# A change to a kernel

A Trainium2 kernel in Tile for eight cores. Each change is traced through the code before it is run; then its result is given, and at the end why.

## The reference

~~~python
import numpy as np
import jax
import jax.numpy as jnp
def _softmax(x, axis=-1):
    return jax.nn.softmax(x, axis=axis)
def _gelu(x):
    return jax.nn.gelu(x, approximate=True)
def _silu(x):
    return jax.nn.silu(x)
def _sigmoid(x):
    return jax.nn.sigmoid(x)
def _layernorm(x, axis=-1, eps=1e-05):
    m = jnp.mean(x, axis=axis, keepdims=True)
    v = jnp.var(x, axis=axis, keepdims=True)
    return (x - m) / jnp.sqrt(v + eps)
def _scatter_add(tgt, idx, src, axis=0):
    return tgt.at[idx].add(src)
def _segment_sum(src, seg, n):
    return jax.ops.segment_sum(src, seg, n)
kernel_name = 'mk_adaln_ffn_d1_seqx_r4_7113fd'
def setup_float32(seed: int=0):
    np.random.seed(seed)
    _w = jnp.asarray
    def _rec_inputs():
        import jax
        import jax.numpy as jnp
        _rk = jax.random.key(0)
        x = -0.000125 + 0.9999 * jax.random.normal(jax.random.fold_in(_rk, 1), (128, 64, 256), jnp.float32)
        _lenS = 64 - jax.random.randint(jax.random.fold_in(_rk, 7), (128,), 0, max(1, 64 // 4) + 1, jnp.int32)
        _lenS2 = 64 - jax.random.randint(jax.random.fold_in(_rk, 8), (128,), 0, max(1, 64 // 4) + 1, jnp.int32)
        cond_1024 = -0.00493535 + 1.00056 * jax.random.normal(jax.random.fold_in(_rk, 11), (128, 256), jnp.float32)
        return (x, cond_1024)
    x, cond_1024 = _rec_inputs()
    def _L0_cond_setup():
        import jax, jax.numpy as jnp
        import numpy as np
        import math
        N, T, D, H = (64, 128, 256, 256)
        key = jax.random.key(0)
        k1, k2, k3, k4 = jax.random.split(key, 4)
        x = jax.random.normal(k1, (N, T, D), dtype=jnp.float32)
        h0 = jax.random.normal(k2, (N, H), dtype=jnp.float32)
        Wx = jax.random.normal(k3, (D, H), dtype=jnp.float32) / math.sqrt(D)
        Wh = jax.random.normal(k4, (H, H), dtype=jnp.float32) / math.sqrt(H)
        b = jnp.zeros((H,), dtype=jnp.float32)
        return {'x': x, 'h0': h0, 'Wx': Wx, 'Wh': Wh, 'b': b}
    _L0_cond_all = _L0_cond_setup()
    _L0_cond_in = {k: v for k, v in _L0_cond_all.items() if k in ('Wx', 'Wh', 'b')}
    del _L0_cond_all
    def _L0_ffn_setup():
        import jax, jax.numpy as jnp
        import numpy as np
        B, S, D, E = (2, 512, 256, 8)
        key = jax.random.key(0)
        ks = jax.random.split(key, 5)
        x = jax.random.normal(ks[0], (B, S, D), dtype=jnp.float32)
        router_w = jax.random.normal(ks[1], (E, D), dtype=jnp.float32) * 0.02
        router_b = jnp.zeros((E,), dtype=jnp.float32)
        expert_w = jax.random.normal(ks[2], (E, D, D), dtype=jnp.float32) * 0.02
        expert_b = jnp.zeros((E, D), dtype=jnp.float32)
        return {'x': x, 'router_w': router_w, 'router_b': router_b, 'expert_w': expert_w, 'expert_b': expert_b}
    _L0_ffn_all = _L0_ffn_setup()
    _L0_ffn_in = {k: v for k, v in _L0_ffn_all.items() if k in ('router_w', 'router_b', 'expert_w', 'expert_b')}
    del _L0_ffn_all
    return {'x': x, 'cond_1024': cond_1024, 'L0_cond_Wx': _L0_cond_in['Wx'], 'L0_cond_Wh': _L0_cond_in['Wh'], 'L0_cond_b': _L0_cond_in['b'], 'L0_ffn_router_w': _L0_ffn_in['router_w'], 'L0_ffn_router_b': _L0_ffn_in['router_b'], 'L0_ffn_expert_w': _L0_ffn_in['expert_w'], 'L0_ffn_expert_b': _L0_ffn_in['expert_b']}
def reference_float32(x, cond_1024, L0_cond_Wx, L0_cond_Wh, L0_cond_b, L0_ffn_router_w, L0_ffn_router_b, L0_ffn_expert_w, L0_ffn_expert_b):
    import jax
    import jax.numpy as jnp
    def _L0_cond_ref(x, h0, Wx, Wh, b):
        import jax, jax.numpy as jnp
        import numpy as np
        import math
        N, T, D, H = (64, 128, 256, 256)
        xW = jnp.einsum('ntd,dh->nth', x, Wx) + b
        def step(prev_h, xw_t):
            next_h = jnp.tanh(prev_h @ Wh + xw_t)
            return (next_h, next_h)
        _, hs = jax.lax.scan(step, h0, jnp.swapaxes(xW, 0, 1))
        return jnp.swapaxes(hs, 0, 1)
    def _L0_ffn_ref(x, router_w, router_b, expert_w, expert_b):
        import jax, jax.numpy as jnp
        import numpy as np
        B, S, D, E = (2, 512, 256, 8)
        logits = jnp.einsum('bsd,ed->bse', x, router_w) + router_b
        probs = jax.nn.softmax(logits, axis=-1)
        weights = jnp.max(probs, axis=-1)
        top1 = jnp.argmax(probs, axis=-1)
        y_all = jnp.einsum('bsd,eod->bseo', x, expert_w) + expert_b
        y = jnp.take_along_axis(y_all, top1[:, :, None, None], axis=2)[:, :, 0, :]
        out = y * weights[:, :, None]
        return out
    x = x + _L0_ffn_ref(_L0_cond_ref(x, cond_1024, L0_cond_Wx, L0_cond_Wh, L0_cond_b), L0_ffn_router_w, L0_ffn_router_b, L0_ffn_expert_w, L0_ffn_expert_b)
    return x
_drawn_inputs = setup_float32
def setup_float32(seed=0):
    import zlib
    import numpy as np
    out = dict(_drawn_inputs(seed))
    spreads = {'L0_cond_b': (0.0, 0.426),
     'L0_ffn_router_b': (0.0, 0.286),
     'L0_ffn_expert_b': (0.0, 0.457)}
    factors = {'cond_1024': 7.126}
    for name, (base, spread) in spreads.items():
        noise = np.random.default_rng([zlib.crc32(name.encode()), seed]).standard_normal(out[name].shape)
        drawn = base * np.exp(spread * noise) if base else spread * noise
        out[name] = jnp.asarray(drawn.astype(out[name].dtype))
    for name, factor in factors.items():
        out[name] = (out[name] * factor).astype(out[name].dtype)
    return out
def setup_inputs():
    return {k: jnp.asarray(v).astype(jnp.bfloat16) for k, v in setup_float32(0).items()}
def reference(**inputs):
    out = reference_float32(**{k: v.astype(jnp.float32) for k, v in inputs.items()})
    return jax.tree.map(lambda v: v.astype(jnp.bfloat16), out)
~~~

## The kernel

This version passes the check below.

~~~python
from contextlib import ExitStack
import concourse.bass as bass
import concourse.tile as tile
from concourse import mybir
from concourse.libnrt import get_dma_mask_from_physical, logical_to_physical_core_id, PhysicalAddress
from concourse.masks import make_identity
BF = mybir.dt.bfloat16
F32 = mybir.dt.float32
U32 = mybir.dt.uint32
AF = mybir.ActivationFunctionType
ALU = mybir.AluOpType
ET = mybir.EngineType
N, T, D, E = 16, 64, 256, 8
TB = 8
NB = T // TB
def input_shard_spec():
    ax = ("core_a", "core_b", "hbm")
    return {"x": (ax, None, None), "cond_1024": (ax, None)}
def kernel(tc, ins, outs):
    nc = tc.nc
    x, h0 = ins["x"], ins["cond_1024"]
    Wx, Wh, bvec = ins["L0_cond_Wx"], ins["L0_cond_Wh"], ins["L0_cond_b"]
    rw, rb = ins["L0_ffn_router_w"], ins["L0_ffn_router_b"]
    ew, eb = ins["L0_ffn_expert_w"], ins["L0_ffn_expert_b"]
    out = outs[0]
    with ExitStack() as st:
        cpool = st.enter_context(tc.sbuf_pool(name="const", bufs=1))
        wpool = st.enter_context(tc.sbuf_pool(name="work", bufs=2))
        mpool = st.enter_context(tc.sbuf_pool(name="mask", bufs=4))
        pacc = st.enter_context(tc.psum_pool(name="pacc", bufs=2))
        pmo = st.enter_context(tc.psum_pool(name="pmo", bufs=2))
        pmk = st.enter_context(tc.psum_pool(name="pmk", bufs=1))
        pms = st.enter_context(tc.psum_pool(name="pms", bufs=1))
        xs = cpool.tile([128, NB, D], BF, name="xs")
        xv = x.rearrange("n (b t) d -> b t n d", t=TB)
        wh = cpool.tile([128, 2, 256], BF, name="wh")
        wx = cpool.tile([128, 2, 256], BF, name="wx")
        h0s = cpool.tile([128, D], BF, name="h0s")
        brow = cpool.tile([128, 256], BF, name="brow")
        rrow = cpool.tile([128, E], BF, name="rrow")
        ebp = cpool.tile([128, D], BF, name="ebp")
        rws = cpool.tile([128, D], BF, name="rws")
        ews = [cpool.tile([128, 2, D], BF, name=f"ews{e}") for e in range(E)]
        ones = cpool.tile([128, 128], BF, name="ones")
        ident = cpool.tile([128, 128], BF, name="ident")
        iota = cpool.tile([128, E], F32, name="iota")
        warm = cpool.tile([1, 8], F32, name="warm")
        oh = [cpool.tile([128, 128], BF, name=f"oh{i}") for i in range(2)]
        make_identity(nc, ident[:])
        nc.vector.memset(h0s[:], 0.0)
        nc.vector.memset(brow[:], 0.0)
        nc.vector.memset(rrow[:], 0.0)
        nc.vector.memset(ones[:], 0.0)
        nc.vector.memset(ones[0:1, :], 1.0)
        nc.vector.memset(warm[:], 0.0)
        nc.vector.memset(rws[:], 0.0)
        nc.vector.memset(ebp[:], 0.0)
        for o in oh:
            nc.vector.memset(o[:], 0.0)
        nc.gpsimd.iota(iota[:], pattern=[[1, E]], base=0, channel_multiplier=0,
                       allow_small_or_imprecise_dtypes=True)
        def load_x(eng, b):
            eng.dma_start(out=xs[:, b, :], in_=xv[b])
        load_x(nc.sync, 0)
        nc.scalar.dma_start(out=h0s[0:N, :], in_=h0[:, :])
        nc.sync.dma_start(out=wx[:], in_=Wx.rearrange("(k p) h -> p k h", p=128))
        nc.scalar.dma_start(out=wh[:], in_=Wh.rearrange("(k p) h -> p k h", p=128))
        nc.sync.dma_start(out=brow[0:1, :], in_=bvec.rearrange("(o h) -> o h", o=1))
        load_x(nc.sync, 1)
        nc.sync.dma_start(out=rws[0:E, :], in_=rw[:, :])
        nc.sync.dma_start(out=rrow[0:1, :], in_=rb.rearrange("(o h) -> o h", o=1))
        nc.sync.dma_start(out=ebp[0:E, :], in_=eb[:, :])
        for e in range(E):
            nc.sync.dma_start(out=ews[e][:], in_=ew[e].rearrange("(c p) d -> p c d", p=128))
            if e % 2 == 1:
                load_x(nc.sync, 2 + e // 2)
        load_x(nc.sync, 6)
        load_x(nc.sync, 7)
        nc.scalar.activation(out=warm[:], in_=warm[:], func=AF.Tanh)
        hT = [cpool.tile([128, 2, 128], BF, name=f"hT{b}") for b in range(NB)]
        h0T = cpool.tile([128, 2, N], BF, name="h0T")
        xT = [cpool.tile([128, 2, 128], BF, name=f"xT{b}") for b in range(2)]
        ewT = [cpool.tile([128, 2, D], BF, name=f"ewT{e}") for e in range(E)]
        rwT = cpool.tile([128, 2, E], BF, name="rwT")
        mine = [cpool.tile([128, D], BF, name=f"mine{b}") for b in range(NB)]
        stage = nc.dram_tensor("stage", [8 * N, T, D], BF)
        sv = stage[:, :, :].rearrange("(r n) (b t) d -> b r t n d", n=N, t=TB)
        acc = {}
        def XT(b):
            def f():
                p = pms.tile([128, 2, 128], BF, name="misc")
                for k in range(2):
                    nc.tensor.transpose(p[:, k, :], xs[:, b, k * 128:(k + 1) * 128], ident[:])
                nc.vector.tensor_copy(xT[b % 2][:], p[:])
            return f
        def XP(b, m):
            def f():
                a = acc[b, m] = pacc.tile([128, 128], F32, name=f"acc{m}")
                for k in range(2):
                    nc.tensor.matmul(a[:], wx[:, k, m * 128:(m + 1) * 128], xT[b % 2][:, k, :],
                                     start=(k == 0), stop=False, skip_group_check=True)
                nc.tensor.matmul(a[:], brow[:, m * 128:(m + 1) * 128], ones[:],
                                 start=False, stop=False, skip_group_check=True)
            return f
        def WT(e):
            def f():
                p = pmk.tile([128, 2, 256], BF, name="mk")
                for k in range(2):
                    for c in range(2):
                        nc.tensor.transpose(p[:, k, c * 128:(c + 1) * 128],
                                            ews[e][:, c, k * 128:(k + 1) * 128], ident[:])
                nc.vector.tensor_copy(ewT[e][:], p[:])
            return f
        def WR():
            p = pms.tile([128, 2, 128], BF, name="misc")
            for k in range(2):
                nc.tensor.transpose(p[:, k, :], rws[:, k * 128:(k + 1) * 128], ident[:])
            nc.vector.tensor_copy(rwT[:], p[:, :, 0:E])
        S = {}
        def LG(b):
            def f():
                p = pms.tile([128, E], F32, name="misc")
                for k in range(2):
                    nc.tensor.matmul(p[:], hT[b][:, k, :], rwT[:, k, :], start=(k == 0), stop=False)
                nc.tensor.matmul(p[:], ones[:], rrow[:], start=False, stop=True)
                l = wpool.tile([128, E], F32, name="l")
                v8 = wpool.tile([128, 8], F32, name="v8")
                i8 = wpool.tile([128, 8], U32, name="i8")
                i1 = wpool.tile([128, 1], F32, name="i1")
                ex = wpool.tile([128, E], F32, name="ex")
                nc.vector.tensor_copy(l[:], p[:])
                nc.vector.max(out=v8[:], in_=l[:])
                nc.vector.max_index(out=i8[:], in_max=v8[:], in_values=l[:])
                nc.vector.tensor_copy(i1[:], i8[:, 0:1])
                nc.vector.tensor_scalar(oh[b % 2][:, 0:E], iota[:], i1[:], None, op0=ALU.is_equal)
                nc.vector.tensor_scalar(ex[:], v8[:], v8[:, 0:1], None, op0=ALU.subtract)
                S[b, "ex"] = ex
            return f
        def EX(b):
            def f():
                ss = wpool.tile([128, 1], F32, name="ss")
                w = wpool.tile([128, 1], F32, name="w")
                ex = S[b, "ex"]
                nc.scalar.activation(out=ex[:], in_=ex[:], func=AF.Exp, accum_out=ss[:])
                nc.vector.reciprocal(w[:], ss[:])
                S[b, "w"] = w
            return f
        def K(b, q):
            def f():
                mk = pmk.tile([128, 2, 128], F32, name="mk")
                for j in range(2):
                    e = 2 * q + j
                    nc.tensor.matmul(mk[:, j, :], oh[b % 2][:, e:e + 1].to_broadcast([128, 128]), ident[:],
                                     start=True, stop=True, skip_group_check=True)
                ms = mpool.tile([128, 2, 128], BF, name="ms")
                nc.scalar.copy(out=ms[:], in_=mk[:])
                mh = mpool.tile([128, 2, 2, 128], BF, name="mh")
                nc.vector.tensor_tensor(
                    out=mh[:],
                    in0=hT[b][:].unsqueeze(2).to_broadcast([128, 2, 2, 128]),
                    in1=ms[:].unsqueeze(1).to_broadcast([128, 2, 2, 128]), op=ALU.mult)
                for j in range(2):
                    S[b, "mh", 2 * q + j] = (mh, j)
            return f
        def OT(b):
            def f():
                p = pms.tile([128, 128], F32, name="misc")
                nc.tensor.matmul(p[:], oh[b % 2][:], ident[:], start=True, stop=True)
                o = wpool.tile([128, 128], BF, name="ohT")
                nc.vector.tensor_copy(o[:], p[:])
                S[b, "ohT"] = o
            return f
        def M(b, i):
            def f():
                if i == 0:
                    S[b, "mo"] = pmo.tile([128, D], F32, name="mo")
                mo = S[b, "mo"]
                if i < 16:
                    e, k = i // 2, i % 2
                    mh, j = S[b, "mh", e]
                    nc.tensor.matmul(mo[:], mh[:, k, j, :], ewT[e][:, k, :], start=(i == 0), stop=False)
                else:
                    nc.tensor.matmul(mo[:], S[b, "ohT"][:], ebp[:], start=False, stop=True)
            return f
        def EP(b):
            def f():
                nc.vector.scalar_tensor_tensor(out=mine[b][:], in0=S[b, "mo"][:], scalar=S[b, "w"][:],
                                               in1=xs[:, b, :], op0=ALU.mult, op1=ALU.add)
            return f
        def Ms(b, lo, hi):
            return [M(b, i) for i in range(lo, hi)] if b >= 0 else []
        def sched(b):
            s = [[] for _ in range(TB)]
            p, pp = b - 1, b - 2
            if b == 0:
                s[0] += [XT(1), WR]
                for e in range(E):
                    s[min(7, e)] += [WT(e)]
                s[3] += [XP(1, 0)]
                s[4] += [XP(1, 1)]
                return s
            nx = b + 1 < NB
            s[0] += [LG(p)]
            if nx:
                s[1] += [XT(b + 1)]
                s[5] += [XP(b + 1, 0)]
                s[6] += [XP(b + 1, 1)]
            if pp >= 0:
                s[0] += Ms(pp, 3, 5)
                s[1] += Ms(pp, 5, 7)
                s[2] += Ms(pp, 7, 10)
                s[3] += Ms(pp, 10, 12)
                s[4] += Ms(pp, 12, 15)
                s[5] += Ms(pp, 15, 17)
                s[6] += [EP(pp)]
            s[3] += [K(p, 0), EX(p)]
            s[4] += [K(p, 1)]
            s[5] += [K(p, 2)]
            s[6] += [K(p, 3)]
            s[7] += [OT(p)] + Ms(p, 0, 3)
            return s
        groups = [list(range(8))]
        ov = out.rearrange("(r n) (b t) d -> b t n r d", n=N, t=TB)
        def send(b):
            for arm in tc.SwitchCoreId(engines=[ET.Pool, ET.SP], n=128):
                rank = arm.logical % 8
                base = arm.logical - rank
                phys = lambda r: logical_to_physical_core_id(base + r, arm.node_id_4)
                if rank == 0:
                    cc.wait_entry_barrier(synchronizes=[])
                    tot = sum(get_dma_mask_from_physical(phys(r), arm.pa.phys).bit_count() for r in range(1, 8))
                    nc.sync.dma_start(out=ov[b, :, :, 0, :], in_=mine[b][:])
                    cc.wait_inc(cc.sems[b], tot, acquire=[stage[:, b * TB:(b + 1) * TB, :]])
                    nc.sync.dma_start(out=out[N:, b * TB:(b + 1) * TB, :], in_=stage[N:, b * TB:(b + 1) * TB, :])
                else:
                    dst = phys(0)
                    mask = get_dma_mask_from_physical(arm.pa.phys, dst)
                    tgt = PhysicalAddress.from_phys(dst, node_id=arm.node_id_4)
                    cc.remote_dma(sv[b, rank], mine[b][:], remote_sem=cc.sems[b],
                                  pid=tgt.pnc, routing_id=tgt.rid, dma_engine_mask=mask)
        with tc.collective(replica_groups=groups, shared_outs=[stage[:, :, :]], sems=NB) as cc:
            with tc.manual_schedule(engines={ET.PE, ET.Activation, ET.DVE}):
                p = pms.tile([128, 2, 128], BF, name="misc")
                for k in range(2):
                    nc.tensor.transpose(p[:, k, :], h0s[:, k * 128:(k + 1) * 128], ident[:])
                nc.vector.tensor_copy(h0T[:], p[:, :, 0:N])
                XT(0)()
                XP(0, 0)()
                XP(0, 1)()
                for b in range(NB):
                    side = sched(b)
                    for t in range(TB):
                        if t == 0:
                            src = (lambda k: h0T[:, k, :]) if b == 0 else (lambda k: hT[b - 1][:, k, 112:128])
                        else:
                            src = lambda k: hT[b][:, k, (t - 1) * N:t * N]
                        sl = slice(t * N, (t + 1) * N)
                        for m in range(2):
                            for k in range(2):
                                nc.tensor.matmul(acc[b, m][:, sl], wh[:, k, m * 128:(m + 1) * 128], src(k),
                                                 start=False, stop=False, skip_group_check=True)
                            nc.scalar.activation(out=hT[b][:, m, sl], in_=acc[b, m][:, sl], func=AF.Tanh)
                        for f in side[t]:
                            f()
                    if b >= 2:
                        send(b - 2)
                b = NB - 1
                LG(b)()
                for f in Ms(b - 1, 3, 17):
                    f()
                EP(b - 1)()
                send(b - 1)
                for q in range(4):
                    K(b, q)()
                OT(b)()
                EX(b)()
                for f in Ms(b, 0, 17):
                    f()
                EP(b)()
                send(b)
~~~

## The check

Each version is built for the chip and then run in the instruction-level simulator with its race detector on. The run must end, and the outputs must be finite and agree with the reference within bounds. A version can fail by a data race, a semaphore race, a deadlock, NaN or inf, wrong values, a read of memory that it has not written, or a refusal by the build. The simulator fills memory that was never written with NaN and refuses most reads of bytes that still belong to an earlier tile. Tile gives a tile its slot at its first write; tiles of one tag take their slots in the order in which the code first writes them, while other ready work may be reordered; a deadlock over slots is found when the kernel is built.

## Change 1, to the kernel above

~~~diff
--- before.py
+++ after.py
@@ -43,39 +43,45 @@
         ews = [cpool.tile([128, 2, D], BF, name=f"ews{e}") for e in range(E)]
         ones = cpool.tile([128, 128], BF, name="ones")
         ident = cpool.tile([128, 128], BF, name="ident")
+        zer = cpool.tile([128, 512], BF, name="zer")
         iota = cpool.tile([128, E], F32, name="iota")
+        iotap = cpool.tile([128, 1], F32, name="iotap")
+        iota8 = cpool.tile([128, E, 128], BF, name="iota8")
+        bcol = cpool.tile([128, 2], F32, name="bcol")
         warm = cpool.tile([1, 8], F32, name="warm")
-        oh = [cpool.tile([128, 128], BF, name=f"oh{i}") for i in range(2)]
-        make_identity(nc, ident[:])
+        nc.gpsimd.dma_start(out=xs[:, 0, :], in_=xv[0])
         nc.vector.memset(h0s[:], 0.0)
+        nc.vector.memset(zer[:], 0.0)
         nc.vector.memset(brow[:], 0.0)
+        nc.vector.memset(warm[:], 0.0)
         nc.vector.memset(rrow[:], 0.0)
+        nc.vector.memset(rws[:], 0.0)
         nc.vector.memset(ones[:], 0.0)
         nc.vector.memset(ones[0:1, :], 1.0)
-        nc.vector.memset(warm[:], 0.0)
-        nc.vector.memset(rws[:], 0.0)
         nc.vector.memset(ebp[:], 0.0)
-        for o in oh:
-            nc.vector.memset(o[:], 0.0)
+        make_identity(nc, ident[:])
         nc.gpsimd.iota(iota[:], pattern=[[1, E]], base=0, channel_multiplier=0,
+                       allow_small_or_imprecise_dtypes=True)
+        nc.gpsimd.iota(iotap[:], pattern=[[0, 1]], base=0, channel_multiplier=1,
+                       allow_small_or_imprecise_dtypes=True)
+        nc.gpsimd.iota(iota8[:], pattern=[[1, E], [0, 128]], base=0, channel_multiplier=0,
                        allow_small_or_imprecise_dtypes=True)
         def load_x(eng, b):
             eng.dma_start(out=xs[:, b, :], in_=xv[b])
-        load_x(nc.sync, 0)
-        nc.scalar.dma_start(out=h0s[0:N, :], in_=h0[:, :])
         nc.sync.dma_start(out=wx[:], in_=Wx.rearrange("(k p) h -> p k h", p=128))
+        nc.sync.dma_start(out=h0s[0:N, :], in_=h0[:, :])
         nc.scalar.dma_start(out=wh[:], in_=Wh.rearrange("(k p) h -> p k h", p=128))
         nc.sync.dma_start(out=brow[0:1, :], in_=bvec.rearrange("(o h) -> o h", o=1))
         load_x(nc.sync, 1)
         nc.sync.dma_start(out=rws[0:E, :], in_=rw[:, :])
         nc.sync.dma_start(out=rrow[0:1, :], in_=rb.rearrange("(o h) -> o h", o=1))
-        nc.sync.dma_start(out=ebp[0:E, :], in_=eb[:, :])
         for e in range(E):
             nc.sync.dma_start(out=ews[e][:], in_=ew[e].rearrange("(c p) d -> p c d", p=128))
-            if e % 2 == 1:
-                load_x(nc.sync, 2 + e // 2)
-        load_x(nc.sync, 6)
-        load_x(nc.sync, 7)
+            if e == 3:
+                load_x(nc.sync, 2)
+        nc.sync.dma_start(out=ebp[0:E, :], in_=eb[:, :])
+        for b in range(3, NB):
+            load_x(nc.sync, b)
         nc.scalar.activation(out=warm[:], in_=warm[:], func=AF.Tanh)
         hT = [cpool.tile([128, 2, 128], BF, name=f"hT{b}") for b in range(NB)]
         h0T = cpool.tile([128, 2, N], BF, name="h0T")
@@ -86,25 +92,46 @@
         stage = nc.dram_tensor("stage", [8 * N, T, D], BF)
         sv = stage[:, :, :].rearrange("(r n) (b t) d -> b r t n d", n=N, t=TB)
         acc = {}
-        def XT(b):
-            def f():
-                p = pms.tile([128, 2, 128], BF, name="misc")
-                for k in range(2):
-                    nc.tensor.transpose(p[:, k, :], xs[:, b, k * 128:(k + 1) * 128], ident[:])
-                nc.vector.tensor_copy(xT[b % 2][:], p[:])
-            return f
-        def XP(b, m):
+        S = {}
+        def XT(b, k):
+            def f():
+                if k == 0:
+                    S[b, "xp"] = pms.tile([128, 2, 128], BF, name="misc")
+                nc.tensor.transpose(S[b, "xp"][:, k, :], xs[:, b, k * 128:(k + 1) * 128], ident[:])
+            return f
+        def XC(b, eng):
+            def f():
+                if eng is nc.scalar:
+                    nc.scalar.copy(out=xT[b % 2][:], in_=S[b, "xp"][:])
+                else:
+                    eng.tensor_copy(xT[b % 2][:], S[b, "xp"][:])
+            return f
+        def AI(b, m):
             def f():
                 a = acc[b, m] = pacc.tile([128, 128], F32, name=f"acc{m}")
-                for k in range(2):
-                    nc.tensor.matmul(a[:], wx[:, k, m * 128:(m + 1) * 128], xT[b % 2][:, k, :],
-                                     start=(k == 0), stop=False, skip_group_check=True)
-                nc.tensor.matmul(a[:], brow[:, m * 128:(m + 1) * 128], ones[:],
+                nc.scalar.activation(out=a[:], in_=zer[:, 0:128], func=AF.Identity, bias=bcol[:, m:m + 1])
+            return f
+        def XP(b, m, k):
+            def f():
+                if b < 2 and k == 0:
+                    acc[b, m] = pacc.tile([128, 128], F32, name=f"acc{m}")
+                nc.tensor.matmul(acc[b, m][:], wx[:, k, m * 128:(m + 1) * 128], xT[b % 2][:, k, :],
+                                 start=(b < 2 and k == 0), stop=False, skip_group_check=True)
+            return f
+        def XB(b, m):
+            def f():
+                nc.tensor.matmul(acc[b, m][:], brow[:, m * 128:(m + 1) * 128], ones[:],
                                  start=False, stop=False, skip_group_check=True)
             return f
+        def BC():
+            p = pms.tile([128, 2], F32, name="misc")
+            for m in range(2):
+                nc.tensor.matmul(p[:, m:m + 1], brow[:, m * 128:(m + 1) * 128], ones[:, 0:1],
+                                 start=True, stop=True, skip_group_check=True)
+            nc.vector.tensor_copy(bcol[:], p[:])
         def WT(e):
             def f():
-                p = pmk.tile([128, 2, 256], BF, name="mk")
+                p = pmo.tile([128, 2, 256], BF, name="mo")
                 for k in range(2):
                     for c in range(2):
                         nc.tensor.transpose(p[:, k, c * 128:(c + 1) * 128],
@@ -116,25 +143,27 @@
             for k in range(2):
                 nc.tensor.transpose(p[:, k, :], rws[:, k * 128:(k + 1) * 128], ident[:])
             nc.vector.tensor_copy(rwT[:], p[:, :, 0:E])
-        S = {}
         def LG(b):
             def f():
                 p = pms.tile([128, E], F32, name="misc")
                 for k in range(2):
                     nc.tensor.matmul(p[:], hT[b][:, k, :], rwT[:, k, :], start=(k == 0), stop=False)
                 nc.tensor.matmul(p[:], ones[:], rrow[:], start=False, stop=True)
-                l = wpool.tile([128, E], F32, name="l")
                 v8 = wpool.tile([128, 8], F32, name="v8")
                 i8 = wpool.tile([128, 8], U32, name="i8")
-                i1 = wpool.tile([128, 1], F32, name="i1")
+                ib = wpool.tile([128, 1], BF, name="ib")
                 ex = wpool.tile([128, E], F32, name="ex")
-                nc.vector.tensor_copy(l[:], p[:])
-                nc.vector.max(out=v8[:], in_=l[:])
-                nc.vector.max_index(out=i8[:], in_max=v8[:], in_values=l[:])
-                nc.vector.tensor_copy(i1[:], i8[:, 0:1])
-                nc.vector.tensor_scalar(oh[b % 2][:, 0:E], iota[:], i1[:], None, op0=ALU.is_equal)
+                nc.vector.max(out=v8[:], in_=p[:])
+                nc.vector.max_index(out=i8[:], in_max=v8[:], in_values=p[:])
+                nc.vector.tensor_copy(ib[:], i8[:, 0:1])
                 nc.vector.tensor_scalar(ex[:], v8[:], v8[:, 0:1], None, op0=ALU.subtract)
-                S[b, "ex"] = ex
+                S[b, "ex"], S[b, "ib"] = ex, ib
+                if b == NB - 1:
+                    i1 = wpool.tile([128, 1], F32, name="i1")
+                    oh = wpool.tile([128, E], F32, name="oh")
+                    nc.vector.tensor_copy(i1[:], i8[:, 0:1])
+                    nc.vector.tensor_scalar(oh[:], iota[:], i1[:], None, op0=ALU.is_equal)
+                    S[b, "oh"] = oh
             return f
         def EX(b):
             def f():
@@ -145,42 +174,51 @@
                 nc.vector.reciprocal(w[:], ss[:])
                 S[b, "w"] = w
             return f
-        def K(b, q):
-            def f():
-                mk = pmk.tile([128, 2, 128], F32, name="mk")
-                for j in range(2):
-                    e = 2 * q + j
-                    nc.tensor.matmul(mk[:, j, :], oh[b % 2][:, e:e + 1].to_broadcast([128, 128]), ident[:],
-                                     start=True, stop=True, skip_group_check=True)
-                ms = mpool.tile([128, 2, 128], BF, name="ms")
-                nc.scalar.copy(out=ms[:], in_=mk[:])
-                mh = mpool.tile([128, 2, 2, 128], BF, name="mh")
+        def K(b):
+            def f():
+                mk = pmk.tile([128, 128], F32, name="mk")
+                nc.tensor.matmul(mk[:], S[b, "ib"][:].to_broadcast([128, 128]), ident[:], start=True, stop=True)
+                ix = wpool.tile([128, 128], BF, name="ix")
+                nc.scalar.copy(out=ix[:], in_=mk[:])
+                S[b, "ix"] = ix
+            return f
+        def OT(b):
+            def f():
+                o = wpool.tile([128, 128], BF, name="ohT")
+                nc.vector.tensor_scalar(o[:], S[b, "ix"][:], iotap[:], None, op0=ALU.is_equal)
+                S[b, "ohT"] = o
+            return f
+        def EQ(b, g):
+            def f():
+                mq = mpool.tile([128, 4, 128], BF, name="mq")
+                nc.vector.tensor_tensor(out=mq[:], in0=S[b, "ix"][:].unsqueeze(1).to_broadcast([128, 4, 128]),
+                                        in1=iota8[:, 4 * g:4 * g + 4, :], op=ALU.is_equal)
+                S[b, "mq", g] = mq
+            return f
+        def MH(b, q):
+            def f():
+                mq = S[b, "mq", q // 2][:, 2 * (q % 2):2 * (q % 2) + 2, :]
+                mh = mpool.tile([128, 2, 2, 128], BF, name=f"mh{q}")
                 nc.vector.tensor_tensor(
                     out=mh[:],
                     in0=hT[b][:].unsqueeze(2).to_broadcast([128, 2, 2, 128]),
-                    in1=ms[:].unsqueeze(1).to_broadcast([128, 2, 2, 128]), op=ALU.mult)
+                    in1=mq.unsqueeze(1).to_broadcast([128, 2, 2, 128]), op=ALU.mult)
                 for j in range(2):
                     S[b, "mh", 2 * q + j] = (mh, j)
             return f
-        def OT(b):
-            def f():
-                p = pms.tile([128, 128], F32, name="misc")
-                nc.tensor.matmul(p[:], oh[b % 2][:], ident[:], start=True, stop=True)
-                o = wpool.tile([128, 128], BF, name="ohT")
-                nc.vector.tensor_copy(o[:], p[:])
-                S[b, "ohT"] = o
+        def MB(b, c):
+            def f():
+                if c == 0:
+                    S[b, "mo"] = pmo.tile([128, D], F32, name="mo")
+                nc.tensor.matmul(S[b, "mo"][:, c * 128:(c + 1) * 128], S[b, "ohT"][:], ebp[:, c * 128:(c + 1) * 128],
+                                 start=True, stop=False, skip_group_check=True)
             return f
         def M(b, i):
             def f():
-                if i == 0:
-                    S[b, "mo"] = pmo.tile([128, D], F32, name="mo")
-                mo = S[b, "mo"]
-                if i < 16:
-                    e, k = i // 2, i % 2
-                    mh, j = S[b, "mh", e]
-                    nc.tensor.matmul(mo[:], mh[:, k, j, :], ewT[e][:, k, :], start=(i == 0), stop=False)
-                else:
-                    nc.tensor.matmul(mo[:], S[b, "ohT"][:], ebp[:], start=False, stop=True)
+                e, k = i // 2, i % 2
+                mh, j = S[b, "mh", e]
+                nc.tensor.matmul(S[b, "mo"][:], mh[:, k, j, :], ewT[e][:, k, :],
+                                 start=False, stop=(i == 15), skip_group_check=True)
             return f
         def EP(b):
             def f():
@@ -189,35 +227,45 @@
             return f
         def Ms(b, lo, hi):
             return [M(b, i) for i in range(lo, hi)] if b >= 0 else []
+        M0 = 6
         def sched(b):
             s = [[] for _ in range(TB)]
             p, pp = b - 1, b - 2
+            nx = b + 1 < NB
             if b == 0:
-                s[0] += [XT(1), WR]
-                for e in range(E):
-                    s[min(7, e)] += [WT(e)]
-                s[3] += [XP(1, 0)]
-                s[4] += [XP(1, 1)]
+                s[0] += [BC]
+                s[2] += [XT(1, 0)]
+                s[3] += [XT(1, 1), XC(1, nc.vector)]
+                s[1] += [WR]
+                s[4] += [XP(1, 0, 0)]
+                s[5] += [XP(1, 0, 1), XB(1, 0)]
+                s[6] += [XP(1, 1, 0), WT(0)]
+                s[7] += [XP(1, 1, 1), XB(1, 1), WT(1)]
                 return s
-            nx = b + 1 < NB
             s[0] += [LG(p)]
             if nx:
-                s[1] += [XT(b + 1)]
-                s[5] += [XP(b + 1, 0)]
-                s[6] += [XP(b + 1, 1)]
+                s[0] += [AI(b + 1, 0)]
+                s[1] += [XT(b + 1, 0), AI(b + 1, 1)]
+                s[2] += [XT(b + 1, 1), XC(b + 1, nc.scalar)]
+                s[4] += [XP(b + 1, 0, 0)]
+                s[5] += [XP(b + 1, 0, 1)]
+                s[6] += [XP(b + 1, 1, 0)]
+                s[7] += [XP(b + 1, 1, 1)]
+            s[3] += [K(p), EQ(p, 0), OT(p), MH(p, 0)]
+            s[4] += [MB(p, 0), MH(p, 1)]
+            s[5] += [EX(p), MB(p, 1), EQ(p, 1)]
+            s[6] += [MH(p, 2)]
+            for t in range(TB):
+                i = 2 * ((t - M0) % TB)
+                if t >= M0:
+                    s[t] += Ms(p, i, i + 2)
+                elif pp >= 0:
+                    s[t] += Ms(pp, i, i + 2)
+                elif b == 1 and t + 2 < E:
+                    s[t] += [WT(t + 2)]
             if pp >= 0:
-                s[0] += Ms(pp, 3, 5)
-                s[1] += Ms(pp, 5, 7)
-                s[2] += Ms(pp, 7, 10)
-                s[3] += Ms(pp, 10, 12)
-                s[4] += Ms(pp, 12, 15)
-                s[5] += Ms(pp, 15, 17)
                 s[6] += [EP(pp)]
-            s[3] += [K(p, 0), EX(p)]
-            s[4] += [K(p, 1)]
-            s[5] += [K(p, 2)]
-            s[6] += [K(p, 3)]
-            s[7] += [OT(p)] + Ms(p, 0, 3)
+            s[6] += [MH(p, 3)]
             return s
         groups = [list(range(8))]
         ov = out.rearrange("(r n) (b t) d -> b t n r d", n=N, t=TB)
@@ -240,13 +288,20 @@
                                   pid=tgt.pnc, routing_id=tgt.rid, dma_engine_mask=mask)
         with tc.collective(replica_groups=groups, shared_outs=[stage[:, :, :]], sems=NB) as cc:
             with tc.manual_schedule(engines={ET.PE, ET.Activation, ET.DVE}):
-                p = pms.tile([128, 2, 128], BF, name="misc")
+                d = pmk.tile([128, 512], F32, name="mk")
+                for _ in range(6):
+                    nc.tensor.matmul(d[:], zer[:, 0:128], zer[:], start=True, stop=True)
+                XT(0, 0)()
+                XT(0, 1)()
+                XC(0, nc.vector)()
+                p = pmk.tile([128, 2, 128], BF, name="mk")
                 for k in range(2):
                     nc.tensor.transpose(p[:, k, :], h0s[:, k * 128:(k + 1) * 128], ident[:])
                 nc.vector.tensor_copy(h0T[:], p[:, :, 0:N])
-                XT(0)()
-                XP(0, 0)()
-                XP(0, 1)()
+                for m in range(2):
+                    XP(0, m, 0)()
+                    XP(0, m, 1)()
+                    XB(0, m)()
                 for b in range(NB):
                     side = sched(b)
                     for t in range(TB):
@@ -266,15 +321,41 @@
                         send(b - 2)
                 b = NB - 1
                 LG(b)()
-                for f in Ms(b - 1, 3, 17):
+                for f in Ms(b - 1, 2 * (TB - M0), 16):
                     f()
                 EP(b - 1)()
                 send(b - 1)
-                for q in range(4):
-                    K(b, q)()
-                OT(b)()
                 EX(b)()
-                for f in Ms(b, 0, 17):
-                    f()
-                EP(b)()
+                ohw = wpool.tile([128, E], F32, name="ohw")
+                nc.vector.tensor_scalar(ohw[:], S[b, "oh"][:], S[b, "w"][:], None, op0=ALU.mult)
+                y, z = [], {}
+                A = wpool.tile([128, D], F32, name="A")
+                fin = pmo.tile([128, D], F32, name="mo")
+                def select(e):
+                    ye = y[e // 2][:, e % 2, :]
+                    if e % 2:
+                        nc.vector.scalar_tensor_tensor(out=A[:], in0=ye, scalar=ohw[:, e:e + 1],
+                                                       in1=(xs[:, b, :] if e == 1 else A[:]),
+                                                       op0=ALU.mult, op1=ALU.add)
+                    else:
+                        z[e] = wpool.tile([128, D], BF, name=f"z{e}")
+                        nc.scalar.activation(out=z[e][:], in_=ye, func=AF.Copy, scale=S[b, "oh"][:, e:e + 1])
+                for e in range(E):
+                    if e % 2 == 0:
+                        y.append(pacc.tile([128, 2, D], F32, name=f"acc{e // 2 % 2}"))
+                    for k in range(2):
+                        nc.tensor.matmul(y[e // 2][:, e % 2, :], hT[b][:, k, :], ewT[e][:, k, :],
+                                         start=(k == 0), stop=(k == 1), skip_group_check=True)
+                    if e == 3:
+                        K(b)()
+                        OT(b)()
+                    if e > 3:
+                        select(e - 4)
+                nc.tensor.matmul(fin[:], S[b, "ohT"][:], ebp[:], start=True, stop=False)
+                for e in range(4, 8):
+                    select(e)
+                for e in range(0, 8, 2):
+                    nc.tensor.matmul(fin[:], ident[:], z[e][:], start=False, stop=(e == 6))
+                nc.vector.scalar_tensor_tensor(out=mine[b][:], in0=fin[:], scalar=S[b, "w"][:], in1=A[:],
+                                               op0=ALU.mult, op1=ALU.add)
                 send(b)
~~~

### Trace

1. Hunks in order.
 - New constants `zer` [128,512], `iotap` [128,1], `iota8` [128,8,128], `bcol` [128,2]; `oh` tiles removed; `xs[:, 0, :]` is now loaded from `nc.gpsimd`; the other loads are reordered.
 - `XT`/`XC` split the x transpose (tag `misc`). `AI` seeds `acc` from ScalarE for b>=2. `XP`/`XB` write `acc`. `BC` builds `bcol`. `WT` moves to pool `pmo`, tag `mo`.
 - `LG` reads the PSUM logits directly and writes `ib`; `oh` is made only for b=7.
 - `K`, `OT`, `EQ`, `MH` build masks through `ix` and `mq`, tags `mq` and `mh0`..`mh3`.
 - `MB` puts the expert bias first into `mo` in two column halves; `M` now always has `start=False`.
 - `sched` is rewritten with `M0 = 6`. The prologue adds dummy matmuls on tag `mk`. The tail of block 7 uses `y`, `z`, `A`, `fin`.

2. Constants and loads. `zer`, `brow`, `rrow`, `rws`, `ones`, `ebp`, `warm` and `h0s` are all memset in full before the partial DMAs. `iota8` has pattern [[1,8],[0,128]], so slice e holds e everywhere, exact in BF. `iotap` holds the partition number. `load_x` covers b=1, 2 and 3..7, and the gpsimd DMA covers 0, so every block of `xs` is written. `bcol` has no memset, but `BC` copies both columns into it in block 0 at t=0, and `AI` first reads it in block 1. Every new name has a writer before its first reader.

3. `BC`: each m issues a `start=True` matmul into one column of the same bank. The second clears the bits of the first column, not its data. Nothing adds to either column, so the copy reads b for m=0 and m=1. `brow` is nonzero only in row 0, as is `ones`, so the product is the bias.

4. `AI` question: does `nc.scalar.activation(out=a[:], in_=zer[:, 0:128], func=AF.Identity, bias=...)` survive the first `start=False` matmul? ScalarE writes do not touch the bits, so they are as earlier matmuls left them. Tags `acc0` and `acc1` have two slots each, four banks. Blocks 0 and 1 write both slots of each tag with `start=(b < 2 and k == 0)` over columns 0..127, setting those bits; no `start=True` lands there again until the tail. For b=2..7 the bits are set, so the matmuls add to the seed. The seed holds. `AI(b+1)` takes the slot of block b-1, whose last tanh precedes it on ScalarE.

5. PSUM banks: `acc` 4, `mo` 2, `mk` 1, `misc` 1, total 8. `y` tiles are 2*256*4 = 2048 bytes, one bank; `d` is 512*4 = 2048. All fit.

6. Slots of `misc`: block b takes LG at t=0, then XT at t=1 and t=2 with XC at t=2; LG's readers are issued first. Block 0 runs BC, WR, XT(1,0), XT(1,1), XC in turn. No tile is still held when the next is first written.

7. Slots of `mo` with WT. Block 1 issues WT(2)..WT(5) at t=0..3, then MB(0,0) and WT(6) at t=4, then MB(0,1) and WT(7) at t=5. MB(0) holds one slot until EP(0) in block 2; WT(6) and WT(7) share the other, each freed by its copy. Slots come from a free pool at first write, so no wait cycle shows. In block 2 MB(1) takes the slot WT left, and EP(0) follows at t=6. From there two live `mo` tiles fit two slots.

8. `LG`: `max` and `max_index` read one PSUM tensor each, which VectorE allows. `ib` holds 0..7 exactly. `K` gives mk[i,j] = ib[j]; `OT` compares with the partition, giving the one-hot transposed; `EQ` compares with e. `MH(p,3)` runs at t=6 of block b, while M(p,14) runs at t=5 of block b+1. The masks are correct and early enough.

9. `M` trips for p=0: t=6 of block 1 gives i=0,1; t=7 gives 2,3; block 2 t=0 gives 4,5; t=5 gives 14,15 with `stop`; EP(0) at t=6. All 16 run. For p=6 the tail runs `Ms(b - 1, 4, 16)`. The counts agree.

10. `MB` question: does the bias of both halves survive to `M(b, 0)`? `S[b, "mo"]` is one [128,256] F32 tile, 1024 bytes in one bank. MB(b,0) writes columns 0..127 with `start=True`: bits clear over the bank, then set on 0..127. MB(b,1) writes columns 128..255, also `start=True`. The Trainium skill's PSUM page states that such a matmul clears the bits of the whole 2 KiB bank on the quadrants written, here all four. So bits 0..127 go back to clear, with the data kept, and only 128..255 stay set.

11. M(b,0) follows with `start=False` over all 256 columns. Columns 128..255 add to the bias. Columns 0..127 have clear bits, so they are overwritten: the bias there is lost, and the bits become set. M(b,1)..M(b,15) then add properly. No `start=True` touches that bank between. `skip_group_check=True` only silences the group check. Queue order on PE makes this the same on every schedule.

12. Size of the error: `L0_ffn_expert_b` is drawn with spread 0.457, and the factor `w` is the top softmax weight, at least 1/8. EP(b) for b=0..6 thus writes `mine` without w*eb in columns 0..127, an offset of roughly 0.05 to 0.4 per element, on half of the columns of 56 of the 64 time steps. The values are finite, since the overwritten columns receive ordinary products.

13. Tail of block 7: `fin` starts once over 256 columns with the bias, then adds z0, z2, z4, z6; `A` starts from `xs` at e=1 and gathers the odd experts with `ohw`. The sum is x + w*(eb + y). In `y`, the second half's `start=True` clears bits of the finished first half only. `scale` takes a [128,1] F32 operand, which ACTIVATE accepts. `send` is unchanged. This part closes, and block 7 keeps its bias.

14. Weighing: no ordering fault, unwritten read or illegal operand was found. The certain fault is the second `start=True` in `MB`, which makes M(b,0) discard the bias in columns 0..127 for blocks 0..6, with no error raised. The forecast is finite, wrong outputs.

Verdict before the run: it gives wrong values (chance of passing: 6 in 100).

### Result

The version gave wrong values.

~~~text
AssertionError: relative error 6.126425e-02 > 2e-2
assert 0.061264254530950045 < 0.02
~~~

## Trying a fix

Step 10 found it: `MB(b, 1)` repeats `start=True` in the bank of `mo`. The message's relative error, 6.126425e-02 against the bound 2e-2, fits the offset estimated in step 12. Only the first half may clear bits; `BC` and `y` never add to a cleared half.

~~~diff
--- before.py
+++ after.py
@@ -212,5 +212,5 @@
                     S[b, "mo"] = pmo.tile([128, D], F32, name="mo")
                 nc.tensor.matmul(S[b, "mo"][:, c * 128:(c + 1) * 128], S[b, "ohT"][:], ebp[:, c * 128:(c + 1) * 128],
-                                 start=True, stop=False, skip_group_check=True)
+                                 start=(c == 0), stop=False, skip_group_check=True)
             return f
         def M(b, i):
~~~

`MB(b, 0)` clears the bank and sets the bits of columns 0..127. `MB(b, 1)` then finds clear bits in columns 128..255, overwrites old data and sets them, so `M(b, 0)` adds to the bias everywhere. No tile, slot or instruction is added. The remaining risk is a second value fault hidden under the first, such as the `AI` seed, but the bits it needs are set by blocks 0 and 1. Chance of passing: 93 in 100.

The patched version passed the check.

The pass confirms that the second `start=True` in `MB` was the whole of the failure in this check. The patched version was not run on a chip. The patch cures the fault and gives up nothing: the bias still comes first in two column halves, and no wait or instruction is added. It also excludes the risk named in the forecast, a second value fault beyond the bound. No other place needed mending for this check.

## Why change 1 failed

The deciding rule is the Trainium skill's PSUM page: a starting matmul clears bits, not data, over the whole 2 KiB bank on the quadrants written.

In the original kernel `M(b, 0)` started the tile over all 256 columns and the bias came last with `start=False`, so no second start fell in the bank.

A chip would be harmed too; the page records this as measured, with no error raised.

The trace in hindsight. The forecast was right, and by the real cause. Steps 10 and 11 decided it. The counts hold: 8 banks, 16 `M` calls for block 0 ending at t=5 of block 2, and 56 of 64 time steps affected. Step 12's offset is an estimate, and the message names no columns; the pass after one changed flag in `MB` bears the location out. The patched version keeps `AI`, `XP` and the tail of block 7, so its pass supports steps 4 and 13 in the simulator, within the bound. Step 7 leaned on the builder's slot handling; the failing version ran to a comparison, which settles that it built.

To carry over. When the first terms of an accumulation, a bias or any others, are split by columns within one PSUM bank on the same 32-partition quadrants, check that only the first matmul of the accumulation carries `start=True`. A later one clears the bits of the earlier columns, and the next accumulating matmul onto those columns overwrites them.
